# A change to a kernel

A Trainium2 kernel in raw Bass. Each change is traced through the code before it is run; then its result is given, and at the end why.

## The kernel

This version passes the check below. Parts that the changes do not touch are left out, as marked.

~~~python
import math
from contextlib import ExitStack
import concourse.bass as bass
from concourse import mybir
class Chain:
    def __init__(self, engine, semaphore):
# ... lines 7 to 24 stand in the diff
    GH = 8
    NG = H // GH
    NPAIR = GH // 2
    S = 32
    KROW = L + P
    Q = 4
    CQ = NB // Q
    SLOTS = (B + NA) // 2
    SURE = B // 2
    POS = 2 * (SLOTS + 1)
    FIELDS = 8
# ... lines 36 to 41 stand in the diff
    PI_BELOW = 3.141592
    LOG2E = 1.0 / math.log(2.0)
    LN2_HI = 0.693359375
    LN2_LO = math.log(2.0) - LN2_HI
    ctx = ExitStack()
    with ctx:
        def sem(name):
            return ctx.enter_context(nc.semaphore(name))
        def tile(where, name, shape, dt=f32):
            return where.enter_context(nc.sbuf_tensor(name, shape, dt))
        z = tile(ctx, "z", [P, H, COL])
        z_group = z[:, :, :].rearrange("p (g h) n -> p g (h n)", g=NG)
        z_pair = z[:, :, :].rearrange("p (k e) n -> p k e n", e=2)
        z_hcb = z[:, :, :].rearrange("p h (c b) -> p c h b", c=NB)
# ... lines 56 to 61 left out
            x_rev = tile(early, "x_rev", [P, 2, GH * COL])
        w_lo = tile(ctx, "w_lo", [P, NB, L], f32r)
        with ExitStack() as early:
            mag = tile(early, "mag", [P, 2, H, S])
            phase = tile(early, "phase", [P, 2, GH, S])
            turns = tile(early, "turns", [P, 2, GH, S], i32)
            sine = tile(early, "sine", [P, 2, GH, S])
            factor = tile(early, "factor", [P, 2, GH, S])
            swapped = tile(early, "swapped", [P, GH, S])
# ... lines 71 to 83 stand in the diff
        taken = [0]
# ... lines 85 to 93 stand in the diff
        scale2 = small_tile(2 * H, i32)
# ... lines 95 to 131 stand in the diff
        below = ctl_tile(B)
        same = ctl_tile(B)
        rank = ctl_tile(1)
        iota_a = ctl_tile(NA)
        is_a = ctl_tile(NA * B)
        count = ctl_tile(NA)
        pairs_i = ctl_tile(NA, i32)
        less = ctl_tile(NA)
        before = ctl_tile(1)
        pos = ctl_tile(1)
        iota_pos = ctl_tile(POS)
        match = ctl_tile(POS)
        values = ctl_tile(3)
        row = ctl_tile(7 * POS)[0:1, :].rearrange("p (f n) -> p f n", f=7)
        banks = [ctx.enter_context(nc.psum_tensor(f"bank{i}", [P, 512], f32)) for i in range(6)]
        conv_ps = banks[0:NPAIR]
        k_ps = banks[4]
        table_ps = banks[5]
        slot_ps = [[banks[0], banks[1]], [banks[2], banks[3]]]
# ... lines 151 to 158 stand in the diff
        dre_ready = sem("dre_ready")
        e_ready = sem("e_ready")
        mag_ready = sem("mag_ready")
# ... lines 162 to 168 stand in the diff
        factor_ready, swap_ready = sem("factor_ready"), sem("swap_ready")
        left_ready = sem("left_ready")
        skip_ready = sem("skip_ready")
        k_made, k_out = sem("k_made"), sem("k_out")
        k_stored = sem("k_stored")
        zeros_ready, zeros_stored = sem("zeros_ready"), sem("zeros_stored")
# ... lines 175 to 181 stand in the diff
        w_used = sem("w_used")
        z_hi_ready, z_lo_ready = sem("z_hi_ready"), sem("z_lo_ready")
        out_act, out_dve = sem("out_act"), sem("out_dve")
        stored = [sem("stored0"), sem("stored1")]
        all_stored = sem("all_stored")
        NCONST = 16
        block = ctx.enter_context(nc.Block())
        def field(engine, s, f, top):
            return engine.value_load(table[0:1, bass.ds(s * FIELDS + f, 1)], min_val=0, max_val=top)
        def slot_loop(engine, body):
# ... lines 192 to 196 left out
            with engine.Fori(SURE // 2, SLOTS // 2) as t:
                for par in range(2):
                    active = field(engine, 2 * t + par, F_ACTIVE, 1)
                    with engine.If(active == 1):
                        body(2 * t + par, par, t)
        def last_slot(engine, body):
            but_two = engine.value_load(table[0:1, SLOTS * FIELDS + F_NUMBER:SLOTS * FIELDS + F_NUMBER + 1],
                                  min_val=SURE - 2, max_val=SLOTS - 2)
            odd = field(engine, SLOTS, F_ODD, 1)
            with engine.If(odd == 1):
                body(but_two, 0)
            with engine.Else():
# ... lines 209 to 228 stand in the diff
                    sp.wait_ge(x_in_sem, 16 * g)
                if not (isinstance(g, int) and g < 2):
                    sp.wait_ge(conv_done, (g - 1) * NPAIR)
                sp.dma_start(x_rev[:, bass.ds(g % 2, 1), :].rearrange("p o n -> p (o n)"),
                             x_rev_in[bass.ds(g, 1)].rearrange("o p n -> (o p) n")).then_inc(x_rev_in_sem, 16)
                sp.dma_start(z_group[:, bass.ds(g, 1), :].rearrange("p o n -> p (o n)"),
# ... lines 235 to 271 stand in the diff
                        sp.sem_inc(raw_in[q], 16)
            def store_slot(s, par):
                b0 = field(sp, s, F_B0, B - 1)
                b1 = field(sp, s, F_B1, B - 1)
                two = field(sp, s, F_TWO, 1)
                sp.wait_ge(out_act, s + 1)
                sp.wait_ge(out_dve, s + 1)
                sp.dma_start(out[bass.ds(b0, 1)].rearrange("o h n -> (o h) n"),
                             o_tile[0:H, par, :]).then_inc(stored[par], 16)
                sp.dma_start(out[bass.ds(b1, 1)].rearrange("o h n -> (o h) n"),
                             o_tile[H:P, par, :], cond=two == 1).then_inc(stored[par], 16)
# ... lines 283 to 295 left out
        def _(pool):
            chain = Chain(pool, pool_step)
# ... lines 298 to 315 left out
            chain.link(nc.gpsimd.memset(corner, 1.0))
            chain.link(nc.gpsimd.affine_select(out=corner, in_=corner, compare_op=ALU.is_equal, fill=0.0,
                                               base=0, pattern=[[1, S]], channel_multiplier=S))
            chain.link(nc.gpsimd.memset(below, 1.0))
            chain.link(nc.gpsimd.affine_select(out=below, in_=below, compare_op=ALU.is_gt, fill=0.0,
                                               base=0, pattern=[[-1, B]], channel_multiplier=1))
            chain.link(nc.gpsimd.memset(ident[:, :], 1.0))
            chain.link(nc.gpsimd.affine_select(out=ident[:, :], in_=ident[:, :], compare_op=ALU.is_equal, fill=0.0,
# ... lines 324 to 335 stand in the diff
                chain.turn(base + PER * g)
                pool.wait_ge(factor_ready, g + 1)
                if not (isinstance(g, int) and g == 0):
                    pool.wait_ge(k_made, g)
                chain.link(nc.gpsimd.tensor_tensor(left[:, :, :], factor[:, 0, :, :],
                                                   alpha[:, bass.ds(g * GH, GH)].unsqueeze(2).to_broadcast([P, GH, S]),
                                                   ALU.mult))
                pool.wait_ge(swap_ready, 2 * (g + 1))
                chain.link(nc.gpsimd.tensor_tensor(swapped[:, :, :], swapped[:, :, :],
                                                   beta[:, bass.ds(g * GH, GH)].unsqueeze(2).to_broadcast([P, GH, S]),
                                                   ALU.mult))
                nc.gpsimd.tensor_tensor(left[:, :, :], left[:, :, :], swapped[:, :, :], ALU.add).then_inc(left_ready, 1)
                if not (isinstance(g, int) and g == 0):
# ... lines 349 to 357 stand in the diff
                                            z_pair[:, bass.ds(n, 1)].rearrange("p o e n -> p (o e n)"),
                                            mid[:, k % 2, :, :].rearrange("p e n -> p (e n)"), ALU.add).then_inc(added, 1)
            left_factor(0)
            left_factor(1)
            with pool.Fori(0, NG - 2) as g:
                left_factor(g + 2)
                add_masked(g)
            add_masked(NG - 2)
            def add_identity(s):
                for q in range(Q):
                    pool.wait_ge(raw_in[q], 16 * (s + 1))
                    for c in range(CQ * q, CQ * (q + 1)):
# ... lines 370 to 376 stand in the diff
                    add_identity(s)
                with pool.Else():
                    pool.wait_ge(diag_ready, NB * s)
                    pool.sem_inc(diag_ready, NB)
            pool.wait_ge(table_ready, 1)
            with pool.Fori(1, SLOTS) as s:
# ... lines 383 to 415 stand in the diff
                    if not (isinstance(s, int) and s == 0):
                        act.wait_ge(w_used, Q * (s - 1) + q + 1)
# ... lines 418 to 431 stand in the diff
                    act.wait_ge(stored[par], 32 * t)
                nc.scalar.copy(o_tile[:, par, 0:HALF], slot_ps[par][0][:, :]).then_inc(out_act, 1)
            def slot(s, par, t):
                gather_high(s, par)
                first = field(act, s, F_FIRST, 1)
                with act.If(first == 1):
                    split_high(s)
                with act.Else():
                    act.wait_ge(w_hi_ready, Q * s)
                    act.sem_inc(w_hi_ready, Q)
                finish(s - 1, 1 - par, t - 1 + par)
            def finish_last(m, par):
                act.wait_ge(w_used, Q * (m + 2))
                act.wait_ge(stored[par], 16 * (m + (1 - par)))
# ... lines 446 to 453 stand in the diff
        def _(dve):
            v = nc.vector
            chain = Chain(dve, dve_step)
            link = chain.link
            steps = Chain(dve, angle_step)
            def expm1_parts(x, n):
                k, r, e = kint[:, 0:n], rest[:, 0:n], expm[:, 0:n]
                link(v.tensor_scalar(x, x, -87.0, 88.0, ALU.max, ALU.min))
                link(v.tensor_scalar(k, x, LOG2E, None, ALU.mult))
                link(v.scalar_tensor_tensor(r, k, -LN2_HI, x, ALU.mult, ALU.add))
                link(v.scalar_tensor_tensor(r, k, -LN2_LO, r, ALU.mult, ALU.add))
                link(v.tensor_scalar(e, r, 1.0 / math.factorial(7), None, ALU.mult))
                for d in range(6, 0, -1):
                    link(v.scalar_tensor_tensor(e, e, 1.0 / math.factorial(d), r, ALU.add, ALU.mult))
                link(v.tensor_scalar(scale2[:, 0:n], k, 127.0, float(1 << 23), ALU.add, ALU.mult))
            def reduce_angle(r, k, x, quarters, limits, last, link=link):
                if quarters is None:
                    link(v.tensor_scalar(k, x, INV_2PI, None, ALU.mult))
                else:
                    link(v.tensor_scalar(k, x, INV_2PI, quarters, ALU.mult, ALU.add))
                link(v.scalar_tensor_tensor(x, k, -TWO_PI_HI, x, ALU.mult, ALU.add))
# ... lines 475 to 488 stand in the diff
                if not (isinstance(g, int) and g == 0):
                    dve.wait_ge(sine_ready, g)
                steps.link(v.tensor_tensor(phase[:, :, :, :],
                                     phase_dim[:, bass.ds(g * GH, GH)].unsqueeze(1).unsqueeze(3).to_broadcast([P, 2, GH, S]),
                                     power.rearrange("p (e s) -> p e s", e=2).unsqueeze(2).to_broadcast([P, 2, GH, S]),
                                     ALU.mult))
                flat = [a[:, :, :, :].rearrange("p e h s -> p (e h s)") for a in (phase, turns, phase)]
# ... lines 496 to 502 stand in the diff
                                ALU.mult).then_inc(factor_ready, 1)
            def k_rows_out(g):
                dve.wait_ge(k_made, g + 1)
                dve.wait_ge(skip_ready, g + 1)
                if not (isinstance(g, int) and g == 0):
                    dve.wait_ge(k_stored, 16 * g)
                v.tensor_tensor(k_tile[:, :, :].rearrange("a h b -> a (h b)"), k_ps[0:S, 0:GH * S],
                                k_skip[:, :, :].rearrange("a h b -> a (h b)"), ALU.add).then_inc(k_out, 1)
            def mask_pair(g, k):
                n = g * NPAIR + k
                dve.wait_ge(conv_done, n + 1)
                if not (isinstance(n, int) and n < 2):
                    dve.wait_ge(added, n - 1)
                v.tensor_tensor(mid[:, k % 2, :, :], conv_ps[k][:, :].rearrange("p (e n) -> p e n", e=2),
# ... lines 517 to 547 stand in the diff
            link(v.tensor_scalar(same, ids[:, 0:B], own, None, ALU.is_equal))
            link(v.tensor_tensor(same, same, below, ALU.mult))
            link(v.reduce_sum(rank, same, AX))
            is_a3 = is_a.rearrange("p (a b) -> p a b", a=NA)
            link(v.tensor_tensor(is_a3, ids[:, 0:B].unsqueeze(1).to_broadcast([B, NA, B]),
                                 iota_a.unsqueeze(2).to_broadcast([B, NA, B]), ALU.is_equal))
            link(v.reduce_sum(count, is_a3, AX))
            link(v.tensor_scalar(pairs_i, count, 0.5, 0.25, ALU.mult, ALU.add))
            link(v.tensor_scalar(less, iota_a, own, None, ALU.is_lt))
            link(v.tensor_tensor(less, less, pairs_i, ALU.mult))
            link(v.reduce_sum(before, less, AX))
# ... lines 559 to 568 stand in the diff
            link(v_mask)
            dve.wait_ge(table_rows, 1)
            link(v.tensor_copy(row[0:1, 0:3, :], table_ps[0:1, 0:3 * POS].rearrange("p (f n) -> p f n", f=3)))
            there, batch, adapter = (row[0:1, f, :].rearrange("p (s j) -> p j s", j=2) for f in range(3))
# ... lines 573 to 582 left out
            link(v.tensor_copy(out_t[:, F_B0, :], batch[:, 0, :]))
            link(v.tensor_tensor(out_t[:, F_B1, :], batch[:, 1, :], fill, ALU.add))
            link(v.tensor_tensor(out_t[:, F_FIRST, :], change, there[:, 0, :], ALU.mult))
            link(v.tensor_copy(out_t[:, F_ADAPTER, :], adapter[:, 0, :]))
            link(v.tensor_copy(out_t[:, F_TWO, :], there[:, 1, :]))
            link(v.tensor_copy(out_t[:, F_ACTIVE, :], there[:, 0, :]))
            link(v.tensor_scalar(out_t[:, F_NUMBER, ns - 1:ns], number, -2.0, None, ALU.add))
            link(v.tensor_scalar(out_t[:, F_ODD, ns - 1:ns], number, 0.5, -0.25, ALU.mult, ALU.add))
# ... lines 591 to 597 stand in the diff
                mask_pair(g, 0)
                factors(g + 2)
                mask_pair(g, 1)
                mask_pair(g, 2)
                k_rows_out(g + 2)
                mask_pair(g, 3)
            turn(0)
            with dve.Fori(1, NG - 2) as g:
                turn(g)
            for k in range(NPAIR):
                mask_pair(NG - 2, k)
            def split_low(s, q):
                dve.wait_ge(w_hi_ready, Q * s + q + 1)
# ... lines 611 to 626 stand in the diff
                    dve.wait_ge(stored[par], 32 * t)
                v.tensor_copy(o_tile[:, par, HALF:L], slot_ps[par][1][:, :]).then_inc(out_dve, 1)
            def slot(s, par, t):
                gather_low(s, par)
                first = field(dve, s, F_FIRST, 1)
                with dve.If(first == 1):
                    for q in range(Q):
                        split_low(s, q)
                with dve.Else():
                    dve.wait_ge(w_lo_ready, Q * s)
                    dve.sem_inc(w_lo_ready, Q)
                finish(s - 1, 1 - par, t - 1 + par)
            def finish_last(m, par):
# ... lines 640 to 646 stand in the diff
        def _(pe):
            mm = nc.tensor.matmul
            def k_rows_made(g):
                pe.wait_ge(left_ready, g + 1)
                if not (isinstance(g, int) and g == 0):
                    pe.wait_ge(k_out, g)
                for i in range(GH):
                    last = mm(k_ps[0:S, i * S:(i + 1) * S], left[:, i, :], factor[:, 1, i, :], start=True, stop=True)
                last.then_inc(k_made, 1)
            def convolve(g, k):
                pe.wait_ge(strip_in[k], 16 * (g + 1))
                if k == 0:
                    pe.wait_ge(x_rev_in_sem, 16 * (g + 1))
                if not (isinstance(g, int) and g == 0):
                    pe.wait_ge(masked, (g - 1) * NPAIR + k + 1)
                for e in range(2):
                    for d in range(NB):
                        col = (2 * k + e) * COL
                        last = mm(conv_ps[k][:, e * COL + d * B:(e + 1) * COL],
                                  strips[:, k, e, d * P:(d + 1) * P],
# ... lines 667 to 679 stand in the diff
                k_rows_made(g + 2)
                convolve(g, 3)
            turn(0)
            with pe.Fori(1, NG - 2) as g:
                turn(g)
            for g in (NG - 2, NG - 1):
                for k in range(NPAIR):
                    convolve(g, k)
            def slot(s, par, t):
                pe.wait_ge(z_lo_ready, 2 * (s + 1))
# ... lines 690 to 692 left out
                for q in range(Q):
                    pe.wait_ge(w_lo_ready, Q * s + q + 1)
                    for c in range(CQ * q, CQ * (q + 1)):
                        for left_, right in ((z_hi, w_hi), (z_hi, w_lo), (z_lo, w_hi)):
                            for half in range(2):
                                last = mm(slot_ps[par][half][:, :], left_[:, par, c, :],
                                          right[:, c, half * HALF:(half + 1) * HALF],
                                          start=(c == 0 and left_ is z_hi and right is w_hi),
# ... lines 701 to 706 stand in the diff
    import numpy as np
    import concourse.bacc as bacc
    from concourse import mybir as mb
    from concourse.bass_utils import run_bass_kernel_spmd
    x = np.asarray(inputs["x"])
# ... lines 712 to 730 stand in the diff
    nc = bacc.Bacc("TRN2", target_bir_lowering=False, num_devices=1)
    args = [nc.dram_tensor(f"in_{k}", v.shape, mb.dt.from_np(v.dtype), kind="ExternalInput").ap() for k, v in arrays.items()]
    out = nc.dram_tensor("out", (B, H, L), mb.dt.float32, kind="ExternalOutput").ap()
    ssm_conv_then_adapter_kernel(nc, *args, out)
    return run_bass_kernel_spmd(nc, [{f"in_{k}": v for k, v in arrays.items()}], core_ids=[0]).results[0]["out"]
~~~

## The check

Each version is built for the chip and then run in the instruction-level simulator with its race detector on. The run must end, and the outputs must be finite and agree with the reference within bounds. A version can fail by a data race, a semaphore race, a deadlock, NaN or inf, wrong values, a read of memory that it has not written, or a refusal by the build. The simulator fills memory that was never written with NaN and refuses most reads of bytes that still belong to an earlier tile.

## Change 1, to the kernel above

~~~diff
--- before.py
+++ after.py
@@ -7,18 +7,20 @@
         self.engine, self.semaphore, self.base, self.n = engine, semaphore, 0, 0
     def turn(self, base):
         self.base, self.n = base, 0
-    def link(self, instruction):
+    def mark(self, instruction):
         self.n += 1
         instruction.then_inc(self.semaphore, 1)
+    def link(self, instruction):
+        self.mark(instruction)
         self.engine.wait_ge(self.semaphore, self.base + self.n)
-def ssm_conv_then_adapter_kernel(nc, x_in, x_rev_in, ids_in, lens_in, log_dt_in, log_a_in, a_imag_in, c_in, d_in, w_in, out):
+def ssm_conv_then_adapter_kernel(nc, x_in, x_rev_in, control_in, params_in, w_in, out):
     f32, f32r, i32 = mybir.dt.float32, mybir.dt.float32r, mybir.dt.int32
     ALU = mybir.AluOpType
     ACT = mybir.ActivationFunctionType
     AX = mybir.AxisListType.X
     P = 128
     B, H, L = out.shape
-    N = a_imag_in.shape[0]
+    N = P // 2
     NA = w_in.shape[0]
     NB = L // P
     COL = NB * B
@@ -36,6 +38,7 @@
     F_B0, F_B1, F_FIRST, F_ADAPTER, F_TWO, F_ACTIVE, F_NUMBER, F_ODD = range(FIELDS)
     PEEL = 4
     HALF = L // 2
+    MAG_PARTS = ((0, 2 * GH), (2 * GH, H - 2 * GH))
     INV_2PI = 1.0 / (2.0 * math.pi)
     TWO_PI_HI = 6.28125
     TWO_PI_LO = 2.0 * math.pi - TWO_PI_HI
@@ -71,13 +74,12 @@
             left = tile(early, "left", [P, GH, S])
             k_tile = tile(early, "k_tile", [S, GH, S])
             k_skip = tile(early, "k_skip", [S, GH, S])
-            ctl = tile(early, "ctl", [B, 1024])
+            ctl = tile(early, "ctl", [P, 1024])
         w_raw = tile(ctx, "w_raw", [P, NB, L])
-        w_diag = w_raw[:, :, :].rearrange("p c n -> p (c n)")
         with ExitStack() as early:
             strips = tile(early, "strips", [P, NPAIR, 2, L])
             mid = tile(early, "mid", [P, 2, 2, COL])
-            small = tile(early, "small", [P, 36 * H])
+            small = tile(early, "small", [P, 38 * H])
         z_hi = tile(ctx, "z_hi", [P, 2, NB, P], f32r)
         z_lo = tile(ctx, "z_lo", [P, 2, NB, P], f32r)
         o_tile = tile(ctx, "o_tile", [P, 2, L])
@@ -85,9 +87,13 @@
         def small_tile(n, dt=f32, parts=P):
             v = small[0:parts, taken[0]:taken[0] + n]
             taken[0] += n
-            assert taken[0] <= 36 * H
+            assert taken[0] <= 38 * H
             return v if dt == f32 else v.bitcast(dt)
-        exponent = small_tile(2 * H)
+        params = small_tile(6 * H)
+        exponent = params[:, 0:2 * H]
+        a_im, c_ri = params[:, 2 * H:3 * H], params[:, 3 * H:5 * H]
+        c_re, c_im = c_ri[:, 0:H], c_ri[:, H:2 * H]
+        d_row = params[0:S, 5 * H:6 * H]
         kint = small_tile(2 * H, i32)
         rest = small_tile(2 * H)
         expm = small_tile(2 * H)
@@ -95,37 +101,36 @@
         scale2f = scale2.bitcast(f32)
         expd = small_tile(2 * H)
         dt_, ea = expd[:, 0:H], expd[:, H:2 * H]
-        a_im = small_tile(H)
-        c_ri = small_tile(2 * H)
-        c_re, c_im = c_ri[:, 0:H], c_ri[:, H:2 * H]
         dre = small_tile(H)
+        dre_clamped = small_tile(H)
         ang2 = small_tile(2 * H)
         dim = ang2[:, 0:H]
         phase_dim = small_tile(H)
+        angle2 = small_tile(2 * H)
         sin2 = small_tile(2 * H)
-        e_re = small_tile(H)
-        e_im = small_tile(H)
-        n_re = small_tile(H)
-        n_im = small_tile(H)
-        tmp_a = small_tile(H)
-        tmp_b = small_tile(H)
+        e_ri = small_tile(2 * H)
+        c_over_a = ang2
+        signed = c_ri
+        turned = small_tile(2 * H)
+        product = small_tile(2 * H)
+        crossed = small_tile(2 * H)
+        inverse = small_tile(H)
         alpha = small_tile(H)
         beta = small_tile(H)
-        d_row = small_tile(H, parts=S)
         power = small_tile(2 * S)
         cols = small_tile(5)
         quarter, halfpi, sign, lowest, highest = (cols[:, i:i + 1] for i in range(5))
         corner = small_tile(S, parts=S)
         t_iota = small_tile(NB)
-        lens_i = small_tile(B, i32)
-        lens = small_tile(B)
         at = [0]
-        def ctl_tile(n, dt=f32):
-            v = ctl[:, at[0]:at[0] + n]
+        def ctl_tile(n, dt=f32, parts=B):
+            v = ctl[0:parts, at[0]:at[0] + n]
             at[0] += n
             assert at[0] <= 1024
             return v if dt == f32 else v.bitcast(dt)
-        ids_i = ctl_tile(B + 1, i32)
+        control = ctl_tile(2 * B + 1, i32, P)
+        lens_i, ids_i = control[:, 0:B], control[0:B, B:2 * B + 1]
+        lens = ctl_tile(B, parts=P)
         ids = ctl_tile(B + 1)
         wrap = ctl_tile(B + 1)
         own = ids[:, B:B + 1]
@@ -151,8 +156,8 @@
         k_dram = nc.dram_tensor("k_padded", [H, KROW], f32, kind="Internal")
         k_strips = bass.AP(tensor=k_dram, offset=1, ap=[[2 * KROW, H // 2], [1, P], [KROW, 2], [1, L]])
         k_rows = k_dram[:, P:KROW].rearrange("(g h) (a b) -> g a h b", g=NG, a=S)
-        params_in = sem("params_in")
-        control_in = sem("control_in")
+        params_loaded = sem("params_loaded")
+        control_loaded = sem("control_loaded")
         x_in_sem, x_rev_in_sem = sem("x_loaded"), sem("x_rev_loaded")
         consts = sem("consts")
         dve_step, pool_step = sem("dve_step"), sem("pool_step")
@@ -162,7 +167,7 @@
         angles2 = sem("angles2")
         sin2_ready = sem("sin2_ready")
         coef_ready = sem("coef_ready")
-        ctl_ready, slots_placed = sem("ctl_ready"), sem("slots_placed")
+        slots_placed = sem("slots_placed")
         table_rows, table_ready = sem("table_rows"), sem("table_ready")
         angle_step = sem("angle_step")
         angle_ready, sine_ready = sem("angle_ready"), sem("sine_ready")
@@ -175,7 +180,8 @@
         strip_in = [sem(f"strip_in{k}") for k in range(NPAIR)]
         conv_done = sem("conv_done")
         masked = sem("masked")
-        added = sem("added")
+        added, added_last = sem("added"), sem("added_last")
+        early_hi_ready, early_lo_ready = sem("early_hi_ready"), sem("early_lo_ready")
         raw_in = [sem(f"raw_in{q}") for q in range(Q)]
         diag_ready = sem("diag_ready")
         w_hi_ready, w_lo_ready = sem("w_hi_ready"), sem("w_lo_ready")
@@ -209,20 +215,8 @@
                 body(but_two, 1)
         @block.sync
         def _(sp):
-            both = lambda ap: [(0, ap), (N, ap)]
-            for lo, src in both(a_imag_in):
-                sp.dma_start(a_im[lo:lo + N, :], src).then_inc(params_in, 16)
-            for lo, src in both(log_a_in):
-                sp.dma_start(exponent[lo:lo + N, H:2 * H], src).then_inc(params_in, 16)
-            sp.dma_start(exponent[:, 0:H], log_dt_in.to_broadcast([P, H])).then_inc(params_in, 16)
-            for e in range(2):
-                for lo, src in both(c_in[e]):
-                    sp.dma_start(c_ri[lo:lo + N, e * H:(e + 1) * H], src).then_inc(params_in, 16)
-            sp.dma_start(d_row, d_in.to_broadcast([S, H])).then_inc(params_in, 16)
-            sp.dma_start(lens_i, lens_in.to_broadcast([P, B])).then_inc(control_in, 16)
-            sp.dma_start(ids_i[:, 0:B], ids_in.to_broadcast([B, B])).then_inc(control_in, 16)
-            with nc.allow_non_contiguous_dma(reason="one id per partition"):
-                sp.dma_start(ids_i[:, B:B + 1], ids_in.rearrange("a b -> b a")).then_inc(control_in, 16)
+            sp.dma_start(params, params_in).then_inc(params_loaded, 16)
+            sp.dma_start(control, control_in).then_inc(control_loaded, 16)
             def load_x(g):
                 if not (isinstance(g, int) and g == 0):
                     sp.wait_ge(x_rev_in_sem, 16 * g)
@@ -235,37 +229,39 @@
                              x_in[bass.ds(g, 1)].rearrange("o p n -> (o p) n")).then_inc(x_in_sem, 16)
             load_x(0)
             load_x(1)
-            def load_strips(g):
+            def load_strips(g, k):
+                if not (isinstance(g, int) and g == 0):
+                    sp.wait_ge(conv_done, (g - 1) * NPAIR + k + 1)
+                sp.dma_start(strips[:, k, :, :],
+                             k_strips[bass.ds(g * NPAIR + k, 1)].rearrange("o j e m -> (o j) e m")
+                             ).then_inc(strip_in[k], 16)
+            def load_weights(s, adapter, q):
+                if not (isinstance(s, int) and s == 0):
+                    sp.wait_ge(w_lo_ready, Q * (s - 1) + q + 1)
+                sp.dma_start(w_raw[:, CQ * q:CQ * (q + 1), :].rearrange("p c n -> p (c n)"),
+                             w_in[bass.ds(adapter, 1), q].rearrange("o p n -> (o p) n")
+                             ).then_inc(raw_in[q], 16)
+            def strips_of_group(g):
                 sp.wait_ge(k_stored, 16 * (g + 1))
                 for k in range(NPAIR):
-                    if not (isinstance(g, int) and g == 0):
-                        sp.wait_ge(conv_done, (g - 1) * NPAIR + k + 1)
-                    sp.dma_start(strips[:, k, :, :],
-                                 k_strips[bass.ds(g * NPAIR + k, 1)].rearrange("o j e m -> (o j) e m")
-                                 ).then_inc(strip_in[k], 16)
-            def load_weights(s, adapter):
-                for q in range(Q):
-                    if isinstance(s, int) and s == 0:
-                        pass
-                    else:
-                        sp.wait_ge(w_lo_ready, Q * (s - 1) + q + 1)
-                    sp.dma_start(w_raw[:, CQ * q:CQ * (q + 1), :].rearrange("p c n -> p (c n)"),
-                                 w_in[bass.ds(adapter, 1), q].rearrange("o p n -> (o p) n")
-                                 ).then_inc(raw_in[q], 16)
+                    load_strips(g, k)
             sp.wait_ge(zeros_stored, 16)
-            load_strips(0)
+            strips_of_group(0)
             with sp.Fori(1, NG - 1) as g:
-                load_strips(g)
+                strips_of_group(g)
                 load_x(g + 1)
             sp.wait_ge(k_stored, 16 * NG)
             sp.wait_ge(table_ready, 1)
-            load_weights(0, field(sp, 0, F_ADAPTER, NA - 1))
-            load_strips(NG - 1)
+            first_adapter = field(sp, 0, F_ADAPTER, NA - 1)
+            for k in range(NPAIR):
+                load_strips(NG - 1, k)
+                load_weights(0, first_adapter, k)
             def weights_ahead(s):
                 first = field(sp, s, F_FIRST, 1)
                 adapter = field(sp, s, F_ADAPTER, NA - 1)
                 with sp.If(first == 1):
-                    load_weights(s, adapter)
+                    for q in range(Q):
+                        load_weights(s, adapter, q)
                 with sp.Else():
                     for q in range(Q):
                         sp.wait_ge(raw_in[q], 16 * s)
@@ -324,12 +320,13 @@
                                                base=0, pattern=[[-1, P]], channel_multiplier=1))
             constant.link(nc.gpsimd.memset(values[:, 0:1], 1.0))
             pool.wait_ge(dre_ready, 1)
-            for e in range(2):
-                nc.gpsimd.tensor_tensor(mag[:, e, :, :], dre.unsqueeze(2).to_broadcast([P, H, S]),
-                                        power[:, e * S:(e + 1) * S].unsqueeze(1).to_broadcast([P, H, S]),
+            for h, n in MAG_PARTS:
+                nc.gpsimd.tensor_tensor(mag[:, :, h:h + n, :],
+                                        dre[:, h:h + n].unsqueeze(1).unsqueeze(3).to_broadcast([P, 2, n, S]),
+                                        power.rearrange("p (e s) -> p e s", e=2).unsqueeze(2).to_broadcast([P, 2, n, S]),
                                         ALU.mult).then_inc(e_ready, 1)
-            pool.wait_ge(params_in, 16 * 10)
-            pool.wait_ge(coef_ready, 1)
+            pool.wait_ge(params_loaded, 16)
+            pool.wait_ge(coef_ready, 2)
             base = chain.n
             PER = 2
             def left_factor(g):
@@ -349,9 +346,9 @@
                     pool.wait_ge(k_out, g)
                 nc.gpsimd.tensor_tensor(k_skip[:, :, :], d_row[:, bass.ds(g * GH, GH)].unsqueeze(2).to_broadcast([S, GH, S]),
                                         corner.unsqueeze(1).to_broadcast([S, GH, S]), ALU.mult).then_inc(skip_ready, 1)
-            def add_masked(g):
+            def add_masked(g, pairs=NPAIR):
                 pool.wait_ge(x_in_sem, 16 * (g + 1))
-                for k in range(NPAIR):
+                for k in range(pairs):
                     n = g * NPAIR + k
                     pool.wait_ge(masked, n + 1)
                     nc.gpsimd.tensor_tensor(z_pair[:, bass.ds(n, 1)].rearrange("p o e n -> p (o e n)"),
@@ -370,7 +367,7 @@
                         nc.gpsimd.tensor_tensor(w_raw[:, c, c * P:(c + 1) * P], w_raw[:, c, c * P:(c + 1) * P],
                                                 ident[:, :], ALU.add).then_inc(diag_ready, 1)
             add_identity(0)
-            add_masked(NG - 1)
+            add_masked(NG - 1, NPAIR - 1)
             def slot(s):
                 first = field(pool, s, F_FIRST, 1)
                 with pool.If(first == 1):
@@ -383,33 +380,43 @@
                 slot(s)
         @block.scalar
         def _(act):
-            for e in range(2):
-                act.wait_ge(e_ready, e + 1)
-                nc.scalar.activation(mag[:, e, :, :].rearrange("p h s -> p (h s)"),
-                                     mag[:, e, :, :].rearrange("p h s -> p (h s)"), ACT.Exp).then_inc(mag_ready, 1)
+            def magnitudes(part):
+                act.wait_ge(e_ready, part + 1)
+                h, n = MAG_PARTS[part]
+                nc.scalar.activation(mag[:, :, h:h + n, :], mag[:, :, h:h + n, :], ACT.Exp).then_inc(mag_ready, 1)
+            magnitudes(0)
             act.wait_ge(angles2, 1)
-            nc.scalar.activation(sin2, rest, ACT.Sin).then_inc(sin2_ready, 1)
-            def trig(g):
+            nc.scalar.activation(sin2, angle2, ACT.Sin).then_inc(sin2_ready, 1)
+            def sines(g):
                 act.wait_ge(angle_ready, g + 1)
                 if not (isinstance(g, int) and g == 0):
                     act.wait_ge(factor_ready, g)
                 nc.scalar.activation(sine[:, :, :, :].rearrange("p e h s -> p (e h s)"),
                                      phase[:, :, :, :].rearrange("p e h s -> p (e h s)"),
                                      ACT.Sin, bias=halfpi).then_inc(sine_ready, 1)
+            def exchange(g):
                 act.wait_ge(factor_ready, g + 1)
                 if not (isinstance(g, int) and g == 0):
                     act.wait_ge(left_ready, g)
                 nc.scalar.copy(swapped[0:N, :, :], factor[N:P, 0, :, :]).then_inc(swap_ready, 1)
                 nc.scalar.copy(swapped[N:P, :, :], factor[0:N, 0, :, :]).then_inc(swap_ready, 1)
+            def store_k(g):
                 act.wait_ge(k_out, g + 1)
                 act.dma_start(k_rows[g] if isinstance(g, int) else k_rows[bass.ds(g, 1)].rearrange("o a h b -> (o a) h b"),
                               k_tile[:, :, :]).then_inc(k_stored, 16)
+            sines(0)
             act.wait_ge(zeros_ready, 1)
             act.dma_start(k_dram[:, 0:P], mid[0:H, 0, 0, 0:P]).then_inc(zeros_stored, 16)
-            trig(0)
-            trig(1)
+            exchange(0)
+            sines(1)
+            store_k(0)
+            exchange(1)
+            magnitudes(1)
+            store_k(1)
             with act.Fori(2, NG) as g:
-                trig(g)
+                sines(g)
+                exchange(g)
+                store_k(g)
             def split_high(s):
                 for q in range(Q):
                     act.wait_ge(diag_ready, NB * s + CQ * (q + 1))
@@ -418,14 +425,16 @@
                     cs = slice(CQ * q, CQ * (q + 1))
                     nc.scalar.copy(w_hi[:, cs, :].rearrange("p c n -> p (c n)"),
                                    w_raw[:, cs, :].rearrange("p c n -> p (c n)")).then_inc(w_hi_ready, 1)
+            def high_parts(b, par, channels, done):
+                for j in range(2):
+                    nc.scalar.copy(z_hi[:, par, :, j * H + channels.start:j * H + channels.stop],
+                                   z_hcb[:, :, channels, bass.ds(b[j], 1)].rearrange("p c h o -> p c (h o)")
+                                   ).then_inc(done, 1)
             def gather_high(s, par):
                 b = [field(act, s, f, B - 1) for f in (F_B0, F_B1)]
                 if not (isinstance(s, int) and s < 2):
                     act.wait_ge(w_used, Q * (s - 1))
-                for j in range(2):
-                    nc.scalar.copy(z_hi[:, par, :, j * H:(j + 1) * H],
-                                   z_hcb[:, :, :, bass.ds(b[j], 1)].rearrange("p c h o -> p c (h o)")
-                                   ).then_inc(z_hi_ready, 1)
+                high_parts(b, par, slice(0, H), z_hi_ready)
             def finish(s, par, t):
                 act.wait_ge(w_used, Q * (s + 1))
                 if not (isinstance(t, int) and t == 0):
@@ -446,8 +455,13 @@
                 nc.scalar.copy(o_tile[:, par, 0:HALF], slot_ps[par][0][:, :]).then_inc(out_act, 1)
             split_high(0)
             act.wait_ge(table_ready, 1)
-            act.wait_ge(added, NG * NPAIR)
-            gather_high(0, 0)
+            first_slot = [field(act, 0, f, B - 1) for f in (F_B0, F_B1)]
+            act.wait_ge(added, (NG - 1) * NPAIR)
+            act.wait_ge(conv_done, (NG - 1) * NPAIR + 2)
+            high_parts(first_slot, 0, slice(0, H - GH), early_hi_ready)
+            act.wait_ge(added, NG * NPAIR - 1)
+            act.wait_ge(added_last, 1)
+            high_parts(first_slot, 0, slice(H - GH, H), z_hi_ready)
             slot_loop(act, slot)
             last_slot(act, finish_last)
         @block.vector
@@ -475,14 +489,14 @@
                 link(v.scalar_tensor_tensor(r, k, -TWO_PI_LO, x, ALU.mult, ALU.add))
                 last(v.tensor_scalar(r, r, *limits, ALU.max, ALU.min))
             v.memset(mid[0:H, 0, 0, 0:P], 0.0).then_inc(zeros_ready, 1)
-            dve.wait_ge(params_in, 16 * 10)
+            dve.wait_ge(params_loaded, 16)
             expm1_parts(exponent, 2 * H)
             link(v.scalar_tensor_tensor(expd, expm, 1.0, scale2f, ALU.add, ALU.mult))
             v.scalar_tensor_tensor(dre, ea, -1.0, dt_, ALU.mult, ALU.mult).then_inc(dre_ready, 1)
             link(v.tensor_tensor(dim, a_im, dt_, ALU.mult))
-            link(v.tensor_copy(phase_dim, dim))
+            chain.mark(v.tensor_copy(phase_dim, dim))
             link(v.tensor_scalar(ang2[:, H:2 * H], dim, 0.5, None, ALU.mult))
-            reduce_angle(rest, kint, ang2, None, (-PI_BELOW, PI_BELOW), lambda i: i.then_inc(angles2, 1))
+            reduce_angle(angle2, kint, ang2, None, (-PI_BELOW, PI_BELOW), lambda i: i.then_inc(angles2, 1))
             dve.wait_ge(consts, NCONST + 1)
             def angles(g):
                 steps.turn(4 * g)
@@ -496,7 +510,7 @@
                 reduce_angle(*flat, quarter, (lowest, highest), lambda i: i.then_inc(angle_ready, 1), steps.link)
             def factors(g):
                 dve.wait_ge(sine_ready, g + 1)
-                dve.wait_ge(mag_ready, 2)
+                dve.wait_ge(mag_ready, 1 if isinstance(g, int) and g < 2 else 2)
                 if not (isinstance(g, int) and g == 0):
                     dve.wait_ge(k_made, g)
                 v.tensor_tensor(factor[:, :, :, :], sine[:, :, :, :], mag[:, :, bass.ds(g * GH, GH), :],
@@ -517,31 +531,44 @@
                                 mask[:, :, :].rearrange("p c b -> p (c b)").unsqueeze(1).to_broadcast([P, 2, COL]),
                                 ALU.mult).then_inc(masked, 1)
             angles(0)
-            dve.wait_ge(sin2_ready, 1)
-            link(v.tensor_copy(tmp_a, dre))
-            expm1_parts(tmp_a, H)
+            def halves(t):
+                return t.rearrange("p (e h) -> p e h", e=2)
+            def both(t):
+                return t.unsqueeze(1).to_broadcast([P, 2, H])
+            c_ri2, product2, crossed2 = (halves(t) for t in (c_ri, product, crossed))
+            chain.mark(v.tensor_scalar(dre_clamped, dre, 1.0, None, ALU.mult))
+            chain.mark(v.tensor_tensor(product[:, 0:H], ea, ea, ALU.mult))
+            link(v.tensor_tensor(product[:, H:2 * H], a_im, a_im, ALU.mult))
+            link(v.tensor_tensor(inverse, product[:, 0:H], product[:, H:2 * H], ALU.add))
+            link(v.reciprocal(inverse, inverse))
+            chain.mark(v.tensor_tensor(product2, c_ri2, both(ea), ALU.mult))
+            link(v.tensor_tensor(crossed2, c_ri2, both(a_im), ALU.mult))
+            chain.mark(v.tensor_tensor(c_over_a[:, 0:H], crossed[:, H:2 * H], product[:, 0:H], ALU.subtract))
+            link(v.scalar_tensor_tensor(c_over_a[:, H:2 * H], crossed[:, 0:H], -1.0, product[:, H:2 * H],
+                                        ALU.mult, ALU.subtract))
+            link(v.tensor_tensor(halves(c_over_a), halves(c_over_a), both(inverse), ALU.mult))
+            chain.mark(v.tensor_scalar(signed, c_over_a, sign, None, ALU.mult))
+            chain.mark(v.tensor_scalar(turned[:, 0:H], c_over_a[:, H:2 * H], -2.0, None, ALU.mult))
+            chain.mark(v.tensor_scalar(turned[:, H:2 * H], c_over_a[:, 0:H], -2.0, None, ALU.mult))
+            expm1_parts(dre_clamped, H)
             e, sc = expm[:, 0:H], scale2f[:, 0:H]
             link(v.tensor_tensor(e, e, sc, ALU.mult))
             link(v.scalar_tensor_tensor(e, sc, -1.0, e, ALU.add, ALU.add))
+            dve.wait_ge(sin2_ready, 1)
             half_sin, full_sin = sin2[:, H:2 * H], sin2[:, 0:H]
-            link(v.scalar_tensor_tensor(tmp_a, half_sin, -2.0, half_sin, ALU.mult, ALU.mult))
-            link(v.scalar_tensor_tensor(tmp_a, e, 1.0, tmp_a, ALU.add, ALU.mult))
-            link(v.tensor_tensor(e_re, e, tmp_a, ALU.add))
-            link(v.scalar_tensor_tensor(e_im, e, 1.0, full_sin, ALU.add, ALU.mult))
-            def cross(out_, a, b, c, d, op):
-                link(v.tensor_tensor(tmp_a, a, b, ALU.mult))
-                link(v.tensor_tensor(tmp_b, c, d, ALU.mult))
-                link(v.tensor_tensor(out_, tmp_a, tmp_b, op))
-            cross(n_re, c_re, e_re, c_im, e_im, ALU.subtract)
-            cross(n_im, c_re, e_im, c_im, e_re, ALU.add)
-            cross(e, ea, ea, a_im, a_im, ALU.add)
-            link(v.reciprocal(e, e))
-            cross(alpha, n_im, a_im, n_re, ea, ALU.subtract)
-            link(v.tensor_tensor(alpha, alpha, e, ALU.mult))
-            link(v.tensor_scalar(alpha, alpha, sign, None, ALU.mult))
-            cross(beta, n_im, ea, n_re, a_im, ALU.add)
-            v.scalar_tensor_tensor(beta, beta, 2.0, e, ALU.mult, ALU.mult).then_inc(coef_ready, 1)
-            dve.wait_ge(control_in, 16 * 3)
+            chain.mark(v.scalar_tensor_tensor(e_ri[:, H:2 * H], e, 1.0, full_sin, ALU.add, ALU.mult))
+            link(v.scalar_tensor_tensor(product[:, 0:H], half_sin, -2.0, half_sin, ALU.mult, ALU.mult))
+            link(v.scalar_tensor_tensor(product[:, 0:H], e, 1.0, product[:, 0:H], ALU.add, ALU.mult))
+            link(v.tensor_tensor(e_ri[:, 0:H], e, product[:, 0:H], ALU.add))
+            chain.mark(v.tensor_tensor(product, e_ri, signed, ALU.mult))
+            link(v.tensor_tensor(crossed, e_ri, turned, ALU.mult))
+            v.tensor_tensor(alpha, product[:, 0:H], product[:, H:2 * H], ALU.subtract).then_inc(coef_ready, 1)
+            v.tensor_tensor(beta, crossed[:, 0:H], crossed[:, H:2 * H], ALU.add).then_inc(coef_ready, 1)
+            factors(0)
+            angles(1)
+            k_rows_out(0)
+            factors(1)
+            dve.wait_ge(control_loaded, 16)
             link(v.tensor_scalar(wrap, ids_i, 0.0, float(NA), ALU.is_lt, ALU.mult))
             link(v.tensor_tensor(ids, ids_i, wrap, ALU.add))
             link(v.tensor_scalar(ids, ids, 0.0, NA - 1.0, ALU.max, ALU.min))
@@ -559,10 +586,7 @@
             link(v.scalar_tensor_tensor(pos, before, 2.0, rank, ALU.mult, ALU.add))
             link(v.tensor_scalar(match, iota_pos, pos, None, ALU.is_equal))
             v.tensor_copy(values[:, 2:3], own).then_inc(slots_placed, 1)
-            factors(0)
-            angles(1)
-            k_rows_out(0)
-            factors(1)
+            k_rows_out(1)
             link(v.tensor_copy(lens, lens_i))
             v_mask = v.tensor_tensor(mask[:, :, :], lens.unsqueeze(1).to_broadcast([P, NB, B]),
                                      t_iota.unsqueeze(2).to_broadcast([P, NB, B]), ALU.is_gt)
@@ -591,7 +615,6 @@
             link(v.tensor_copy(odd, out_t[:, F_ODD, ns - 1:ns]))
             link(v.scalar_tensor_tensor(out_t[:, F_ODD, ns - 1:ns], odd, -2.0, number, ALU.mult, ALU.add))
             v.memset(table[0:1, 6:7], 0).then_inc(table_ready, 1)
-            k_rows_out(1)
             dve.wait_ge(zeros_stored, 16)
             def turn(g):
                 angles(g + 2)
@@ -611,16 +634,19 @@
                 cs = slice(CQ * q, CQ * (q + 1))
                 v.tensor_tensor(w_lo[:, cs, :], w_raw[:, cs, :], w_hi[:, cs, :].bitcast(f32),
                                 ALU.subtract).then_inc(w_lo_ready, 1)
-            for k in range(NPAIR):
+            for k in range(NPAIR - 1):
                 mask_pair(NG - 1, k)
                 split_low(0, k)
+            def low_parts(b, par, channels, done):
+                for j in range(2):
+                    v.tensor_tensor(z_lo[:, par, :, j * H + channels.start:j * H + channels.stop],
+                                    z_hcb[:, :, channels, bass.ds(b[j], 1)].rearrange("p c h o -> p c (h o)"),
+                                    z_hi[:, par, :, j * H + channels.start:j * H + channels.stop].bitcast(f32),
+                                    ALU.subtract).then_inc(done, 1)
             def gather_low(s, par):
                 b = [field(dve, s, f, B - 1) for f in (F_B0, F_B1)]
                 dve.wait_ge(z_hi_ready, 2 * (s + 1))
-                for j in range(2):
-                    v.tensor_tensor(z_lo[:, par, :, j * H:(j + 1) * H],
-                                    z_hcb[:, :, :, bass.ds(b[j], 1)].rearrange("p c h o -> p c (h o)"),
-                                    z_hi[:, par, :, j * H:(j + 1) * H].bitcast(f32), ALU.subtract).then_inc(z_lo_ready, 1)
+                low_parts(b, par, slice(0, H), z_lo_ready)
             def finish(s, par, t):
                 dve.wait_ge(w_used, Q * (s + 1))
                 if not (isinstance(t, int) and t == 0):
@@ -640,7 +666,18 @@
                 dve.wait_ge(w_used, Q * (m + 2))
                 dve.wait_ge(stored[par], 16 * (m + (1 - par)))
                 v.tensor_copy(o_tile[:, par, HALF:L], slot_ps[par][1][:, :]).then_inc(out_dve, 1)
-            gather_low(0, 0)
+            first_slot = [field(dve, 0, f, B - 1) for f in (F_B0, F_B1)]
+            dve.wait_ge(early_hi_ready, 2)
+            low_parts(first_slot, 0, slice(0, H - GH), early_lo_ready)
+            mask_pair(NG - 1, NPAIR - 1)
+            dve.wait_ge(masked, NG * NPAIR)
+            dve.wait_ge(x_in_sem, 16 * NG)
+            last_pair = z_pair[:, H // 2 - 1, :, :].rearrange("p e n -> p (e n)")
+            v.tensor_tensor(last_pair, last_pair, mid[:, (NPAIR - 1) % 2, :, :].rearrange("p e n -> p (e n)"),
+                            ALU.add).then_inc(added_last, 1)
+            dve.wait_ge(z_hi_ready, 2)
+            low_parts(first_slot, 0, slice(H - GH, H), z_lo_ready)
+            split_low(0, NPAIR - 1)
             slot_loop(dve, slot)
             last_slot(dve, finish_last)
         @block.tensor
@@ -667,13 +704,13 @@
                                   x_rev[:, bass.ds(g % 2, 1), col:col + (NB - d) * B].rearrange("p o n -> p (o n)"),
                                   start=(d == 0), stop=(d == NB - 1))
                 last.then_inc(conv_done, 1)
+            k_rows_made(0)
+            k_rows_made(1)
             pe.wait_ge(consts, NCONST + 1)
             pe.wait_ge(slots_placed, 1)
             for f in range(3):
                 last = mm(table_ps[0:1, f * POS:(f + 1) * POS], values[:, f:f + 1], match, start=True, stop=True)
             last.then_inc(table_rows, 1)
-            k_rows_made(0)
-            k_rows_made(1)
             def turn(g):
                 for k in range(3):
                     convolve(g, k)
@@ -701,6 +738,7 @@
                                           stop=(c == NB - 1 and left_ is z_lo))
                     last.then_inc(w_used, 1)
             pe.wait_ge(masked, NG * NPAIR)
+            pe.wait_ge(early_lo_ready, 2)
             slot(0, 0, 0)
             slot_loop(pe, slot)
 def kernel(**inputs):
@@ -712,19 +750,17 @@
     B, H, L = x.shape
     P, GH, Q = 128, 8, 4
     NB = L // P
-    log_a = np.asarray(inputs["L0_cond_log_A_real"]).T
+    ids, lens = np.asarray(inputs["itok_B_3_7"]), np.asarray(inputs["itok_B_8_3872"])
+    log_dt, log_a, a_imag, c, d = (np.asarray(inputs["L0_cond_" + name])
+                                   for name in ("log_dt", "log_A_real", "A_imag", "C", "D"))
     w = np.asarray(inputs["L1_cond_weight"])
     NA = w.shape[0]
     arrays = {
         "x": x.reshape(B, H // GH, GH, NB, P).transpose(1, 4, 2, 3, 0).reshape(H // GH, P, GH * NB * B),
         "x_rev": x.reshape(B, H // GH, GH, NB, P)[..., ::-1].transpose(1, 4, 2, 3, 0).reshape(H // GH, P, GH * NB * B),
-        "ids": np.asarray(inputs["itok_B_3_7"])[None, :],
-        "lens": np.asarray(inputs["itok_B_8_3872"])[None, :],
-        "log_dt": np.asarray(inputs["L0_cond_log_dt"])[None, :],
-        "log_a": log_a,
-        "a_imag": np.asarray(inputs["L0_cond_A_imag"]).T,
-        "c": np.asarray(inputs["L0_cond_C"]).transpose(2, 1, 0),
-        "d": np.asarray(inputs["L0_cond_D"])[None, :],
+        "control": np.concatenate([np.tile(lens, (P, 1)), np.tile(ids, (P, 1)), np.tile(ids, P // B)[:, None]], 1),
+        "params": np.concatenate([np.tile(log_dt, (P, 1)), *(np.tile(m.T, (2, 1)) for m in (log_a, a_imag, c[..., 0], c[..., 1])),
+                                  np.tile(d, (P, 1))], 1),
         "w": w.reshape(NA, L, Q, NB // Q, P).transpose(0, 2, 4, 3, 1).reshape(NA, Q, P, NB // Q * L),
     }
     arrays = {k: np.ascontiguousarray(v) for k, v in arrays.items()}
~~~

### Trace

1. The diff, in order.
- `Chain` gains `mark` (increment, no wait).
- The signature and `arrays` merge nine inputs into `control` and `params`. `N` becomes P//2 and `MAG_PARTS` is new.
- `ctl` goes from B to P partitions, and `small` from 36H to 38H columns.
- Aliases: `c_over_a` is `ang2`, `signed` is `c_ri`, and `lens` sits in `ctl`.
- Semaphores: `params_loaded` and `control_loaded` replace two; `added_last`, `early_hi_ready`, `early_lo_ready` are new; `ctl_ready` goes.
- Sync interleaves the last strips with weight quarters. Pool builds `mag` by channel parts and adds three of the last four pairs.
- Scalar splits `trig` into `sines`, `exchange`, `store_k`, and gathers slot 0 in two parts.
- Vector rewrites the coefficients, reorders the prologue and takes over the last add. Tensor moves `k_rows_made` before the table matmuls.

2. Sizes. Bank views give 2·COL = 512, so COL = 256; `k_rows` gives L = S·S = 1024, so NB = 8 and B = 32; `o_tile[H:P]` gives H = 64, NG = 8, NPAIR = 4, N = 64. `small`: params 6H, five scratch areas 10H, from `dre` to `beta` 20H, total 36H; then `power` 64, `cols` 5, `corner` 32, `t_iota` 8 columns. That is 2413 of 2432, so the assert holds. Growth is 2·64·4 = 512 bytes per partition. Lines 56 to 61 are left out, so the SBUF total cannot be formed. `ctl` on 128 partitions costs no more, because a partition range is reserved anyway, but it gains 64 columns; NA is not printed, so its 1024 assert remains a small residue.

3. Packed inputs. `params` order is log_dt, log_A, A_imag, C real, C imaginary, D. `exponent` takes columns 0:2H, `a_im` 2H:3H, `c_ri` 3H:5H and `d_row` 5H:6H on S partitions. Tiling the transposes twice fills both halves, as the old pairs of DMAs did. `control` is lens, ids, then ids[p mod 32]; on partitions 0 to 31 `own` gets ids[p]. One DMA per semaphore and a wait of 16 each match; argument order matches `arrays`.

4. Does `mark` leave a read unordered on the Vector engine? The Trainium skill says a same-engine read after write needs a semaphore. Each marked result has a later `link` before its reader, and that wait includes the marked count: `phase_dim` is covered by the 0.5 multiply, `product[:, 0:H]` by the square of `a_im`, `product2` by the `crossed2` link, `c_over_a[:, 0:H]` by the link of its other half, `dre_clamped` by several links, `signed` and `turned` by `expm1_parts`. `e_ri[:, H:2H]` is covered by the three links after it, and the last `product` by the `crossed` link. `alpha` and `beta` are read only by Pool, after `coef_ready` reaches 2. Closed.

5. Do the aliases overwrite live data? `dim` is overwritten as `c_over_a`, but `phase_dim` is already copied and the reduction of `ang2` is linked up to its last reader. `c_ri` is overwritten after the link that covers both products that read it. `rest` is free because Sin now reads `angle2`, which nothing rewrites.

6. Algebra. With a = −ea + i·a_im, c·conj(a) has real part c_im·a_im − c_re·ea and imaginary part −c_re·a_im − c_im·ea: the two `c_over_a` lines. Multiplying by e, alpha is sign·(q_re·e_re − q_im·e_im) and beta is −2·(q_im·e_re + q_re·e_im). The old forms, (n_im·a_im − n_re·ea)·sign/|a|² and 2·(n_im·ea + n_re·a_im)/|a|², are the same values.

7. `mag`. Part 0 is channels 0:16, part 1 is 16:64. `factors(0)` and `factors(1)` use channels 0:8 and 8:16 and wait for `mag_ready` 1; `turn(0)` calls `factors(2)` with a wait of 2, as do the loop trips. Exp on a [P,2,n,S] view has three free dims; the Pool operands have the same form as the `angles` multiply.

8. Prologue deadlock? Vector: `factors(0)`, `angles(1)`, `k_rows_out(0)`, `factors(1)`, control, `slots_placed`, `k_rows_out(1)`. Scalar: `sines(0)`, `exchange(0)`, `sines(1)`, `store_k(0)`, `exchange(1)`, `magnitudes(1)`, `store_k(1)`. `k_rows_out(0)` needs `k_made` 1, hence `left_ready` 1, hence swap 2 and coef 2, all earlier. `factors(1)` needs `sine_ready` 2, and `sines(1)` needs only angle 2 and factor 1. Tensor's `k_rows_made(1)` needs `left_ready` 2 and `k_out` 1, and no slot table. `k_rows_out(1)` waits for `k_stored` 16 from `store_k(0)`. `store_k(1)` then gets `k_out` 2. A middle trip g = 4 waits for `angle_ready` 5, `factor_ready` 5 and `k_out` 5, from `turn(2)`. Loop end: `k_stored` 128. No cycle.

9. Reused memory. By allocation order `w_raw` can cover `mag` through `ctl`. The first weight load waits for `k_stored` 128 and `table_ready`. The moved `lens` is read for the mask before `table_ready`, and `k_rows_out(1)` is now also before it. Strips 0 to 2 can lie under `z_hi`, `z_lo` and `o_tile`, each 8 KiB. The early gather waits for `conv_done` 30, that is, pairs 28 and 29 finished, so strips 0 and 1 are free. Vector's `z_lo` write follows through `early_hi_ready` 2.

10. Final group. Sync: `load_strips(7, k)` waits for `conv_done` 25 to 28, then quarter k loads; `raw_in` goes to 16 each. Pool finishes group 6 (`added` 28), adds identities, then adds pairs 28 to 30 (`added` 31). Vector's masks 28, 29, 30 wait for `added` 27, 28, 29. Scalar's `split_high(0)` needs `diag_ready` 8, which needs no late Vector work. Scalar then sees 28 and 30 and gathers channels 0:56, that is, groups 0 to 6.

11. Does Vector block on itself? After three masks and `split_low` 0 to 2 it waits for `early_hi_ready` 2, reachable from `conv_done` 30 alone. `mask_pair(7, 3)` then waits for `conv_done` 32 and `added` 30, so `mid[1]` from pair 29 is consumed. `masked` 32 is its own increment, and `x_in_sem` 128 comes from the last load. It adds into z pair 31 and raises `added_last`.

12. Scalar needs `added` 31 and `added_last` 1 before channels 56:64; `z_hi_ready` reaches 2, Vector's tail raises `z_lo_ready` to 2, and `split_low(0, 3)` makes `w_lo_ready` 4 in the old order. Tensor waits for `masked` 32, `early_lo_ready` 2 and `z_lo_ready` 2, so banks 0 and 1 have been read by all masks. Slot 1 keeps its 2·(s+1) counts. The two low parts cover 0:56 and 56:64 of both halves.

13. Forecast: no fault follows from the printed lines. The riskiest new access is the early slot-0 gather over memory that strips may still hold; `act.wait_ge(conv_done, (NG - 1) * NPAIR + 2)` closes it. What remains is space in unprinted allocations.

Verdict before the run: it passes the check (chance of passing: 82 in 100).

### Result

The version passed the check.

## Why change 1 passed

A near version failed with a data race:

~~~text
RaceCondition: Single-core race (core 0)
WRITE(w_lo) without proper synchronization with prior op READ(x_rev) which is PE instruction #564, but this WRITE is only synchronized with PE instructions through #563.
Prior Instruction I-3831 :  PE Matmult wait:S[masked]>=28 out=[dt.float32@bank3_set:[[512, 128], [1, 256]]] in=[dt.float32@x_rev_set+3584:[[4096, 128], [1, 256]], dt.float32@strips_set+6144:[[8192, 128], [1, 128]]] start_tensor_calc=True stop_tensor_calc=False tile_size=(128, 128) tile_position=(0, 0) 
[cut]
~~~

From that version to this one:

~~~diff
--- before.py
+++ after.py
@@ -545,5 +545,6 @@
             link(v.tensor_tensor(crossed2, c_ri2, both(a_im), ALU.mult))
             chain.mark(v.tensor_tensor(c_over_a[:, 0:H], crossed[:, H:2 * H], product[:, 0:H], ALU.subtract))
-            link(v.tensor_tensor(c_over_a[:, H:2 * H], crossed[:, 0:H], product[:, H:2 * H], ALU.add))
+            link(v.scalar_tensor_tensor(c_over_a[:, H:2 * H], crossed[:, 0:H], -1.0, product[:, H:2 * H],
+                                        ALU.mult, ALU.subtract))
             link(v.tensor_tensor(halves(c_over_a), halves(c_over_a), both(inverse), ALU.mult))
             chain.mark(v.tensor_scalar(signed, c_over_a, sign, None, ALU.mult))
@@ -637,5 +638,4 @@
                 mask_pair(NG - 1, k)
                 split_low(0, k)
-            split_low(0, NPAIR - 1)
             def low_parts(b, par, channels, done):
                 for j in range(2):
@@ -678,4 +678,5 @@
             dve.wait_ge(z_hi_ready, 2)
             low_parts(first_slot, 0, slice(H - GH, H), z_lo_ready)
+            split_low(0, NPAIR - 1)
             slot_loop(dve, slot)
             last_slot(dve, finish_last)
~~~

The easiest place to break is the write of the last `w_lo` quarter. `x_rev` lives in an `early` scope, and `w_lo` is allocated afterwards, so it can reuse its bytes. The near version's message confirms an overlap: a write of `w_lo` against a matmul reading `x_rev`.

That matmul waits for `masked` at 28, which is `(7 - 1) * 4 + 3 + 1`, so it belongs to `convolve(7, 3)`. Its operands agree: bank 3, strips offset 6144, and `x_rev` offset 3584 = 2048 + 1536.

In the near version `split_low(0, NPAIR - 1)` stood directly after the three-pair loop. Its last matmul guarantee was `conv_done` 31, from `mask_pair(7, 2)`, hence "only synchronized with PE instructions through #563". The writer is that call: it is the only `w_lo` write that moved, and the other splits keep their places in the passing version, which has no race.

Here the call follows `mask_pair(NG - 1, NPAIR - 1)`, whose `dve.wait_ge(conv_done, n + 1)` demands 32. The kernel before the change was protected by the same wait, since its loop masked pair 3 before splitting quarter 3. The rule, from message and code, is that reused bytes may be written only once the write is synchronized with the last reader of those bytes in the old tile, here by a wait.

The other differing line negates the imaginary part of `c_over_a`; it has no bearing on the race, and the near version's values were not shown.

On a chip. No chip run of this version is shown, and a pass in the simulator leaves that open.

The trace in hindsight. The forecast was right. Steps 11 and 12 carry it: `mask_pair(7, 3)` "waits for `conv_done` 32", and the fourth split is placed in the tail after it. They do not link this to memory: step 9 treats `w_raw` over the early tiles and strips under `z_hi`, `z_lo` and `o_tile`, but misses `w_lo` over `x_rev`, the pair that the near version broke. Step 13 therefore named another access as riskiest.

Step 1 is false in "merge nine inputs": seven are merged, namely ids, lens, log_dt, log_a, a_imag, c and d. Step 11 is too narrow in "reachable from `conv_done` 30 alone": the early gather also waits for `table_ready` and for `added` at 28, which does not change its conclusion.

The pass settles the space and the 1024-column assert that step 2 left open over unprinted lines. The exact placement of `x_rev` also rests on left-out lines.

To carry over. When a split or copy into a tile that reuses an earlier scope's bytes is moved past a wait, find the last reader of those bytes in the old tile and check that a wait covering it still precedes the write, even when the moved work needs no data from that wait.
